# A change to a kernel

A Trainium2 kernel in raw Bass. Each change is traced through the code before it is run; then its result is given, and at the end why.

## The inputs

From the reference program:

~~~python
kernel_name = 'mk_gnn_preln_d4_gnn_r16_1cbc2b'
~~~

The reference program's inputs, by name, type and shape:

~~~text
x: float32 [3125, 160]
src: int32 [103125]
dst: int32 [103125]
edge_attr_12: float32 [103125, 12]
edge_attr_16: float32 [103125, 16]
edge_attr_32: float32 [103125, 32]
edge_attr_4: float32 [103125, 4]
node_vec1: float32 [3125, 1]
L0_gnn_W_sc0: float32 [64, 64]
L0_gnn_W_sc1: float32 [32, 32]
L0_gnn_W_l1_0: float32 [64, 64]
L0_gnn_W_l1_1: float32 [32, 32]
L0_gnn_W_fc1: float32 [12, 100]
L0_gnn_W_fc2: float32 [100, 192]
L0_gnn_W_l2_0: float32 [96, 64]
L0_gnn_W_l2_1: float32 [96, 32]
L1_gnn_W1: float32 [64, 8, 64]
L1_gnn_W2: float32 [32, 8, 64]
L1_gnn_W3: float32 [64, 8, 32]
L1_gnn_W4: float32 [32, 8, 32]
L1_gnn_Wm: float32 [160, 160]
L1_gnn_bm: float32 [160]
L1_gnn_Wu: float32 [320, 160]
L1_gnn_bu: float32 [160]
L2_gnn_Wm_ss: float32 [64, 64]
L2_gnn_Wm_vv: float32 [32, 64]
L2_gnn_Wm_sv: float32 [64, 32]
L2_gnn_Wm_vs: float32 [32, 32]
L2_gnn_Lm_s: float32 [64, 64]
L2_gnn_Lm_v: float32 [32, 32]
L2_gnn_Wu_ss: float32 [64, 64, 64]
L2_gnn_Wu_vv: float32 [32, 32, 64]
L2_gnn_Wu_sv: float32 [64, 32, 32]
L2_gnn_Wu_vs: float32 [32, 64, 32]
L2_gnn_Lu_s: float32 [64, 64]
L2_gnn_Lu_v: float32 [32, 32]
L3_gnn_gamma_s: float32 [64]
L3_gnn_beta_s: float32 [64]
L3_gnn_gamma_v: float32 [32]
L3_gnn_Ws_src: float32 [64, 64]
L3_gnn_Wv_src: float32 [32, 32]
L3_gnn_Ws_dst: float32 [64, 64]
L3_gnn_Wv_dst: float32 [32, 32]
L3_gnn_W_rbf: float32 [16, 224]
L3_gnn_W_alpha: float32 [96, 64]
L3_gnn_alpha_dot: float32 [1, 4, 16]
L3_gnn_Ws_val: float32 [96, 64]
L3_gnn_Wv_val: float32 [128, 32]
L3_gnn_Wg: float32 [64, 32]
L3_gnn_w2_ss: float32 [64]
L3_gnn_w2_sv: float32 [64]
L3_gnn_w2_vs: float32 [32]
L3_gnn_w2_vv0: float32 [32]
L3_gnn_w2_vv1: float32 [32]
L3_gnn_Ws_vlin: float32 [96, 64]
L3_gnn_Wv_vlin: float32 [128, 32]
L3_gnn_Wps: float32 [64, 64]
L3_gnn_Wpv: float32 [32, 32]
~~~

## The kernel

This version passes the check below. Parts that the changes do not touch are left out, as marked.

~~~python
import itertools
from contextlib import ExitStack
import numpy as np
import concourse.bass as bass
from concourse import mybir
ALU = mybir.AluOpType
ACT = mybir.ActivationFunctionType
AX = mybir.AxisListType
F32 = mybir.dt.float32
F16 = mybir.dt.float16
I32 = mybir.dt.int32
U32 = mybir.dt.uint32
P = 128
# ... lines 14 to 16 left out
CS, CV = 64, 32
# ... lines 18 to 36 left out
PAIR = 2
# ... lines 38 to 51 left out
D_SRC, D_LOC, D_E4, D_AGAIN, D_E12, D_E16 = 0, 1, 2, 6, 8, 20
WORDS_D = 36
PW = PAIR * WORDS_D
S_DST, S_NODE, S_LOC, S_E4, S_E32 = 0, 1, 2, 3, 7
WORDS_S = 39
# ... lines 57 to 80 left out
    def after(self, k=None):
# ... lines 82 to 87 left out
def free(ap, *dims):
    return bass.AP(ap.tensor, ap.offset, [list(ap.ap[0])] + [list(d) for d in dims])
# ... lines 90 to 136 left out
def stage_sort(nc, A, K, first_layer):
    with ExitStack() as ctx:
# ... lines 139 to 192 left out
        bins_out, cleared, zeros_written, spread = sem("bins_out"), sem("cleared"), sem("zeros_written"), sem("spread")
        with nc.Block() as block:
# ... lines 195 to 209 left out
            def _(dve):
# ... lines 211 to 215 left out
                dve.wait_ge(spread, 1)
# ... lines 217 to 342 left out
            def _(pool):
                nc.gpsimd.iota(spread_i[:, :], pattern=[[N // PAD_R, PAD_R]], base=0, channel_multiplier=0).then_inc(spread, 1)
# ... lines 345 to 376 left out
        with ExitStack() as ctx2:
# ... lines 378 to 390 left out
            with nc.Block() as block:
# ... lines 392 to 409 left out
                def _(act):
                    act.sem_inc(rows_built, 2)
                    def rows(c, k, loaded):
# ... lines 413 to 419 left out
                        nc.scalar.copy(d[:, :, D_E4:D_E4 + 4], ea4[:, k])
# ... lines 421 to 545 left out
def stage_norm(nc, K, H, tag, clear, load):
    with ExitStack() as ctx:
# ... lines 548 to 553 left out
        with nc.Block() as block:
# ... lines 555 to 571 left out
            def _(act):
                act.wait_ge(var_ready, 1)
                nc.scalar.activation(std[:, :], var[:, :], ACT.Sqrt, bias=eps[:, 0:1], scale=1.0 / D).then_inc(std_ready, 1)
def stage_project(nc, K, H, W1, W2, scale, first, second, tag):
    dests = (first,) if second is None else (first, second)
    with ExitStack() as ctx:
# ... lines 578 to 580 left out
        bank = lambda n: [ctx.enter_context(nc.psum_tensor(f"{tag}_{n}{k}", [P, 512], F32)) for k in range(2)]
# ... lines 582 to 585 left out
        with nc.Block() as block:
            @block.vector
            def _(dve):
                for b in range(NB):
                    k = b % 2
                    dve.wait_ge(projected, b + 1)
                    for n, dest in enumerate(dests):
                        to, of = dest[:, b, :], out[k][:, n * D:(n + 1) * D]
                        if scale is None:
                            ins = nc.vector.tensor_copy(to, of)
                        else:
                            ins = nc.vector.tensor_scalar(to, of, scale[:, b:b + 1], None, ALU.mult)
# ... lines 598 to 626 left out
def stage_layer0(nc, A, K):
    SIN, COS = float(np.sin(np.pi / 8)), float(np.cos(np.pi / 8))
    RN, NEF = A["L0_gnn_W_fc1"].shape[1], A["L0_gnn_W_fc1"].shape[0]
    WN = 2 * CS + 2 * CV
    MS = CS + CV
    MW = 4 * MS
    AHEAD = 4
    QUADS = -(-QUADS_D // AHEAD) * AHEAD
    with ExitStack() as ctx:
# ... lines 636 to 638 left out
        l2_0, l2_1 = sb("l2_0", [MS, CS]), sb("l2_1_by_axis", [P, 3, 3 * CV])
        bins = sb("pair_bins", [1, 10 * P // PAIR], I32)
        def node_tables(ctx2, rank):
# ... lines 642 to 651 left out
            def load_layer(sp):
# ... lines 653 to 666 left out
                for i in range(3):
                    to = slice(i * CV, (i + 1) * CV)
                    load(l2_1[to, 0, to], "L0_gnn_W_l2_1", slice(CS, MS))
# ... lines 670 to 674 left out
            def norm_and_store(dve):
# ... lines 676 to 695 left out
                o = COS * 8.0 ** -0.5 * MS ** -0.5
                scaled(l2_0[0:CS, :], o)
                scaled(l2_0[CS:MS, :], o * 3.0 ** -0.5)
# ... lines 699 to 727 left out
            def copy_turned(act):
                act.wait_ge(var_ready, 1)
                nc.scalar.activation(std[:, :], var[:, :], ACT.Sqrt, bias=eps[:, 0:1], scale=1.0 / D).then_inc(std_ready, 1)
# ... lines 731 to 740 left out
        pay = [sb(f"edge_rows{k}", [P, QUAD, WORDS_D]) for k in range(AHEAD)]
# ... lines 742 to 744 left out
        AT_S, UW, AT_DOT, AT_Y1 = 3 * CV, MS + 2 * CV, MS + 2 * CV, 2 * MS
        ON_DVE = 2
        wx = [sb(f"w_times_rows{k}", [P, QUAD, 2, UW]) for k in range(2)]
        dots = sb("dot_parts", [P, QUAD, 3, CV])
        msg = [sb(f"messages{k}", [P, QUAD, MW]) for k in range(2)]
        hot = [sb(f"node_onehot{k}", [P, QUAD, P]) for k in range(2)]
        with ExitStack() as inner:
# ... lines 752 to 763 left out
            with nc.Block() as block:
                @block.sync
                def _(sp):
                    with sp.Fori(0, ITERS + 1) as it:
                        for k in range(AHEAD):
# ... lines 769 to 773 left out
                            sp.dma_start(pay[k][:, :, :], K["rows_d"][bass.ds(at, QUAD * P), :].rearrange("(s p) w -> p s w", p=P)).then_inc(pay_in[k], 16)
                @block.gpsimd
                def _(pool):
                    with pool.Fori(0, ITERS + 1) as it:
                        for k in range(AHEAD):
                            pool.wait_ge(pay_in[k], 16 * it + 16)
                            pool.sem_inc(pool_seen, 1)
                            for s in range(QUAD):
                                pool.indirect_dma_start(xg[k][:, s, :], None, K["table0"],
                                                        bass.IndirectOffsetOnAxis(ap=pay[k][:, s, D_SRC:D_SRC + 1].bitcast(U32), axis=0)).then_inc(xg_in[k], 16)
# ... lines 784 to 786 left out
                def _(act):
                    def copy(n):
                        act.wait_ge(turned, n)
                        nc.scalar.copy(pay_t[:, :, :].rearrange("p h e -> p (h e)"), p_turn[0:PW, 0:QUAD // PAIR * P]).then_inc(turn_copied, 1)
                    def silu(n):
                        act.wait_ge(hid_done, n)
                        nc.scalar.activation(hid[:, :], p_hid[0:RN, :], ACT.Silu, scale=NEF ** -0.5).then_inc(silu_done, 1)
                    def scale(u, n):
                        act.wait_ge(wx_made, n)
                        for s in range(QUAD):
                            ins = nc.scalar.activation(msg[u % 2][:, s, 0:UW], wx[u % 2][:, s, 0, :], ACT.Copy, scale=pay[u][:, s, D_E4:D_E4 + 1])
                        for s in range(ON_DVE, QUAD):
                            for i in range(3):
                                at = AT_Y1 + CS * i
                                ins = nc.scalar.activation(msg[u % 2][:, s, at:at + CS], wx[u % 2][:, s, 1, AT_S:UW], ACT.Copy, scale=pay[u][:, s, D_E4 + 1 + i:D_E4 + 2 + i])
# ... lines 802 to 807 left out
                    scale(0, 3)
                    with act.Fori(0, ITERS) as it:
                        for u in range(AHEAD):
# ... lines 811 to 813 left out
                            scale((u + 1) % AHEAD, q + 4)
                @block.tensor
                def _(pe):
                    def turn_rows(q, u, loaded):
                        pe.wait_ge(pay_in[u], loaded)
                        pe.sem_inc(pe_seen, 1)
                        for h in range(QUAD // PAIR):
                            ins = nc.tensor.transpose(p_turn[0:PW, h * P:(h + 1) * P], pay[u][:, PAIR * h:PAIR * (h + 1), :].rearrange("p s w -> p (s w)"), K["ident"][:, :])
# ... lines 822 to 855 left out
                def _(dve):
                    bin_regs = [dve.alloc_register(f"l0_bin{h}") for h in range(AHEAD * HALVES)]
                    def messages(u, turn, loaded, sums_of=None):
                        k = u % 2
                        m, w = msg[k], wx[k]
                        y1 = lambda slots, *d: free(pay[u][:, 0, D_E4 + 1:D_E4 + 2], [WORDS_D, slots], *d)
                        dve.wait_ge(xg_in[u], loaded)
                        nc.vector.tensor_tensor(hot[k][:, :, :], free(K["iota_f"][:, 1:2], [0, QUAD], [1, P]),
                                                free(pay[u][:, 0, D_LOC:D_LOC + 1], [WORDS_D, QUAD], [0, P]), ALU.is_equal)
# ... lines 865 to 874 left out
                        nc.vector.tensor_tensor(m[:, 0:ON_DVE, AT_Y1:MW].rearrange("p s (i c) -> p s i c", i=3),
                                                free(w[:, 0, 1, AT_S:AT_S + 1], [2 * UW, ON_DVE], [0, 3], [1, CS]), y1(ON_DVE, [1, 3], [0, CS]), ALU.mult)
                        dve.wait_ge(wx_made, turn)
                        nc.vector.tensor_tensor(dots[:, :, :, :], w[:, :, 1, 0:AT_S].rearrange("p s (i c) -> p s i c", i=3), y1(QUAD, [1, 3], [0, CV]), ALU.mult).then_inc(dots_made, 1)
# ... lines 879 to 881 left out
                        nc.vector.tensor_tensor(dots[:, :, 0, :], dots[:, :, 0, :], dots[:, :, 1, :], ALU.add).then_inc(dots_added, 1)
# ... lines 883 to 885 left out
                        nc.vector.tensor_tensor(m[:, :, AT_DOT:AT_Y1], dots[:, :, 0, :], dots[:, :, 2, :], ALU.add).then_inc(msgs, 1)
# ... lines 887 to 902 left out
        with ExitStack() as inner:
# ... lines 904 to 909 left out
            with nc.Block() as block:
# ... lines 911 to 921 left out
                def _(pe):
                    def turn_block(b, k):
                        if b >= 2:
                            pe.wait_ge(copied, b - 1)
                        nc.tensor.transpose(p_t[k][0:MS, 0:P], acc[:, b, AT_S:AT_Y1], K["ident"][:, :])
# ... lines 927 to 930 left out
                    def map_block(b, k):
# ... lines 932 to 934 left out
                        nc.tensor.matmul(p_o[k][:, 0:CS], at_[k][0:MS, 0:P], l2_0[:, :], start=True, stop=True)
# ... lines 936 to 1095 left out
def stage_node_sums(nc, K, table, bins, ring_at, ready_at, free_at, base, acc_s, acc_v, edge_col, channels, blocks, outers, products, tag):
# ... lines 1097 to 1102 left out
    with ExitStack() as ctx:
# ... lines 1104 to 1106 left out
        XW = D + 1
        RW = XW + WORDS_S
        ring = sb("tile_rows", [P, RING_S * QUAD, RW])
        xp = [sb(f"pair_rows{q}", [P, QUAD, RW]) for q in range(QB)]
        xg, pay = [t[:, :, 0:XW] for t in xp], [t[:, :, XW:RW] for t in xp]
# ... lines 1112 to 1122 left out
        with nc.Block() as block:
# ... lines 1124 to 1157 left out
            def _(dve):
                regs = [dve.alloc_register(f"s_bin{channels}_{s}") for s in range(QUAD)]
                def build(it, q):
                    r = q % RING
                    dve.wait_ge(copied, it * QB + (q + 2))
                    nc.vector.tensor_tensor(loc[r][:, :], pay[q][:, :, S_NODE], base[:, bass.ds(it * BATCH_S + QUAD * q, QUAD)], ALU.subtract).then_inc(loc_done, 1)
# ... lines 1164 to 1169 left out
                    for s in range(QUAD):
                        ins = nc.vector.tensor_tensor(eh[r][:, s, 0:channels, :], free(pay[q][:, s, edge_col:edge_col + 1], [1, channels], [0, G]),
# ... lines 1172 to 1249 left out
                def copy(quad, q):
                    act.reg_load(regs, ring_at[0:1, bass.ds(quad * QUAD, QUAD)])
                    landed = act.value_load(ready_at[0:1, bass.ds(quad, 1)], min_val=1, max_val=GROUPS_S + RING_S)
                    act.wait_ge(ready, landed)
                    for s in range(QUAD):
                        at = act.snap(regs[s], min_val=0, max_val=RING_S * QUAD - 1)
                        ins = nc.scalar.copy(xp[q][:, s:s + 1, :], ring[:, bass.ds(at, 1), :])
                    ins.then_inc(copied, 1)
# ... lines 1258 to 1278 left out
        bank = lambda n: [ctx.enter_context(nc.psum_tensor(f"{tag}_{n}{k}", [P, 512], F32)) for k in range(2)]
# ... lines 1280 to 1451 left out
def stage_pair_sums(nc, K, table, bins, acc, tag):
    AHEAD, RING, BANKS, HALVES = 12, 6, 4, QUAD // PAIR
# ... lines 1454 to 1456 left out
    with ExitStack() as ctx:
        sb = lambda n, s, d=F32: ctx.enter_context(nc.sbuf_tensor(tag + "_" + n, s, d))
        sem = ctx.enter_context(Semaphores(nc))
        pay = [sb(f"edge_rows{k}", [P, QUAD, WORDS_S]) for k in range(AHEAD)]
# ... lines 1461 to 1468 left out
        with nc.Block() as block:
            @block.sync
            def _(sp):
                with sp.Fori(0, ITERS) as it:
                    for k in range(AHEAD):
# ... lines 1474 to 1478 left out
                        sp.dma_start(pay[k][:, :, :], K["rows_s"][bass.ds(at, QUAD * P), :].rearrange("(s p) w -> p s w", p=P)).then_inc(pay_in[k], 16)
            @block.gpsimd
            def _(pool):
                with pool.Fori(0, ITERS) as it:
                    for k in range(AHEAD):
# ... lines 1484 to 1487 left out
                        for s in range(QUAD):
                            pool.indirect_dma_start(xg[k][:, s, :], None, table,
                                                    bass.IndirectOffsetOnAxis(ap=pay[k][:, s, S_DST:S_DST + 1].bitcast(U32), axis=0)).then_inc(xg_in[k], 16)
# ... lines 1491 to 1493 left out
            def _(act):
                with act.Fori(0, ITERS) as it:
                    for k in range(AHEAD):
# ... lines 1497 to 1499 left out
                        for s in range(QUAD):
                            ins = nc.scalar.activation(u[r][:, s, 0:D], xg[k][:, s, 0:D], ACT.Copy, scale=pay[k][:, s, S_E4 + 3:S_E4 + 4])
# ... lines 1502 to 1520 left out
            def _(dve):
                regs = [dve.alloc_register(f"l2_bin{h}") for h in range(AHEAD * HALVES)]
                def build(k, loaded, free_at):
# ... lines 1524 to 1527 left out
                    nc.vector.tensor_tensor(hot[r][:, :, :], free(K["iota_f"][:, 1:2], [0, QUAD], [1, P]),
                                            by(pay[k][:, 0, S_LOC:S_LOC + 1], WORDS_S, [0, P]), ALU.is_equal)
                    axes = by(pay[k][:, 0, S_E4:S_E4 + 1], WORDS_S, [1, 3], [0, CV])
# ... lines 1531 to 1866 left out
HEADS, AS, AV = 4, 16, 8
HW = AS + 3 * AV + 1
NEVER = 1e30
def stage_equivariant_norm(nc, K, H, S, gs, bs, gv, gains_in, gains, load):
    with ExitStack() as ctx:
# ... lines 1872 to 1880 left out
        with nc.Block() as block:
# ... lines 1882 to 1908 left out
            def _(act):
                act.wait_ge(squares_ready, 1)
                nc.scalar.activation(var[:, :], var[:, :], ACT.Sqrt, bias=eps[:, 0:1], scale=1.0 / CS)
                nc.scalar.activation(rms[:, :], rms[:, :], ACT.Sqrt, bias=eps[:, 0:1], scale=1.0 / CV).then_inc(roots_ready, 1)
def stage_layer3(nc, A, K):
# ... lines 1914 to 1917 left out
    MS, FW, WN = CS + CV, 4 * P, 2 * CS + 3 * CV
    SW, D_E16Y = P // PAIR, WORDS_D
    LEAD, BIN_PAIRS = 3, 10 * P // PAIR
    with ExitStack() as ctx:
# ... lines 1922 to 1929 left out
        sel, apart = sb("sel", [P, HEADS, P], BF16), sb("apart", [P, P], BF16)
# ... lines 1931 to 1933 left out
        with ExitStack() as inner:
# ... lines 1935 to 1940 left out
            p_seen, head_rows = sbi("loads_seen", [1, 1]), sbi("head_rows", [P, HEADS])
# ... lines 1942 to 1956 left out
            def load_first(sp):
# ... lines 1958 to 1981 left out
                for at, rows in ((0, slice(0, MS)), (MS, slice(CS, MS))):
# ... lines 1983 to 1986 left out
            def load_rest(sp):
                third = lambda i: slice(CV * (i + 1), CV * (i + 2))
                of_s, of_v, of_x = slice(0, CS), slice(CS, MS), slice(MS, P)
                for w, n in ((w_v, "Wv_val"), (w_hv, "Wv_vlin")):
                    load(sp, w[0:CS, 0, 0:CV], W3(n)[of_s, :])
                    load(sp, w[CS:MS, 0, third(0)], W3(n)[of_v, :])
                    load(sp, w[MS:P, 0, third(1)], W3(n)[of_v, :])
# ... lines 1994 to 1998 left out
                for to, o, at, n in ((w2s, 0, 0, "w2_ss"), (w2s, 0, CS, "w2_vv0"), (w2s, 0, MS, "w2_vv0"),
                                     (w2v, 0, 0, "w2_sv"), (w2v, 0, CS, "w2_vs"), (w2v, 0, MS, "w2_vs"), (w2v, 1, 0, "w2_vs"),
# ... lines 2001 to 2009 left out
            with nc.Block() as block:
# ... lines 2011 to 2015 left out
                def _(dve):
                    v = Steps(dve, w_steps)
                    i12 = K["ident"][:, :]
                    v.link(nc.vector.tensor_tensor(head_rows[:, :], i12[:, 0:HEADS], i12[:, HEADS:2 * HEADS], ALU.add))
                    v.link(nc.vector.tensor_tensor(head_rows[:, :], head_rows[:, :], i12[:, 2 * HEADS:3 * HEADS], ALU.add))
                    v.done(nc.vector.tensor_copy(sel[:, :, :], free(head_rows[:, :], [1, HEADS], [0, P])))
# ... lines 2022 to 2043 left out
                @block.tensor
                def _(pe):
                    pe.wait_ge(w_loaded, 1)
                    nc.tensor.transpose(p_t[0:CS, 0:P], w_a[:, CS:2 * CS], K["ident"][:, :]).then_inc(w_turned, 1)
                    pe.wait_ge(w_copied, 1)
                    nc.tensor.matmul(p_g[:, 0:CV], val_t[:, :], wg[:, :], start=True, stop=True).then_inc(gated, 1)
                @block.scalar
                def _(act):
                    act.wait_ge(w_turned, 1)
                    nc.scalar.copy(val_t[:, :], p_t[0:CS, 0:P]).then_inc(w_copied, 1)
        acc, top = sb("sums", [P, NB, HEADS, HW]), sb("maxima", [P, NB, HEADS])
        with ExitStack() as inner:
            sbi = lambda n, s, d=F32: inner.enter_context(nc.sbuf_tensor("l3_" + n, s, d))
            ps = lambda n, s, d=F32: inner.enter_context(nc.psum_tensor("l3_" + n, s, d))
            semi = inner.enter_context(Semaphores(nc))
            four = lambda n, s, d=F32: [sbi(f"{n}{u}", s, d) for u in range(4)]
            two = lambda n, s, d=F32: [sbi(f"{n}{u}", s, d) for u in range(2)]
            pay, xg = four("edge_rows", [P, PAIR, SW]), four("source_rows", [P, PAIR, D])
            hot = four("node_onehot", [P, PAIR, P])
# ... lines 2063 to 2087 stand in the diff
            logits = p_a[:, 0:AT_HS].rearrange("p (s f) -> p s f", s=PAIR)
            heads_s = p_a[:, AT_HS:AT_HS + PAIR * CS].rearrange("p (s f) -> p s f", s=PAIR)
            values = p_v[:, 0:AT_SUM].rearrange("p (s f) -> p s f", s=PAIR)
            p_sum = p_v[:, AT_SUM:AT_SUM + HEADS * HW]
            pay_in = [semi(f"pay_in{u}") for u in range(4)]
            xg_in = [semi(f"xg_in{u}") for u in range(4)]
            ahead = ("rbf_scaled", "hot_made", "front_turned", "front_copied", "front_done")
            once = ("ux_made", "uv_made", "a_done", "a_scaled", "a_crossed", "msg_made", "shrunk", "dot_uv_made", "a_dots_made",
                    "leaky_made", "leaky_scaled", "spread_made", "val_summed", "b_dots_made", "head_spread_made", "head_summed",
                    "logits_done", "alphas_made", "tanh_done", "gate_made", "lsum_made", "a3_made", "a3_turned", "a3_copied", "heads_done",
                    "max_made", "drop_made", "max_gathered", "shrink_done", "ea_made", "ex_done", "sg_made", "val_made", "b_done", "z_made", "summed", "acc_done")
            twice = ("f_turned", "f_copied", "g_turned", "g_copied", "masked", "max_taken")
            rows_readers = ("rows_used", "b_scaled", "b_crossed")
            plain = ("cleared", "steps", "pool_steps", "pe_seen", "pool_seen", "sp_seen", "dve_seen")
            m = {n: semi(n) for n in ahead + once + twice + rows_readers + plain}
            credit = {n: 1 for n in once} | {n: 2 for n in twice} | {n: 3 for n in rows_readers}
            def value(name, it, u, off=0, k=None):
                per = 2 if name in twice else 1
                return it * (TURN * per) + ((u + off) * per + (per if k is None else k) + credit.get(name, 1))
            PT = 3 * P
            AT_D, AT_SV, AT_V, AT_X = CS, P, P + CS, P + CS + 3 * CV
            with nc.Block() as block:
                @block.sync
                def _(sp):
                    sp.wait_ge(m["cleared"], 1)
                    def load(it, u):
# ... lines 2114 to 2117 left out
                        sp.dma_start(pay[u][:, :, 0:WORDS_D], K["rows_d"][bass.ds(r, PAIR * P), :].rearrange("(s p) w -> p s w", p=P)).then_inc(pay_in[u], 16)
# ... lines 2119 to 2123 left out
                def _(pool):
                    TT = nc.gpsimd.tensor_tensor
                    def wait(n, v):
                        pool.wait_ge(m[n], v)
                        pool.sem_inc(m["pool_seen"], 1)
                    def gather(u, loaded):
                        pool.wait_ge(pay_in[u], loaded)
                        pool.sem_inc(m["pool_seen"], 1)
                        for s in range(PAIR):
                            pool.indirect_dma_start(xg[u][:, s, :], None, K["table0"],
                                                    bass.IndirectOffsetOnAxis(ap=pay[u][:, s, D_SRC:D_SRC + 1].bitcast(U32), axis=0)).then_inc(xg_in[u], 16)
                    def cross(v, n, w, pay_, out, done):
                        y1 = lambda i, *d: free(pay_[:, 0, D_E4 + 1 + i:D_E4 + 2 + i], [SW, PAIR], *d)
                        there, back = crossed[n], crossed_back[n]
                        v.done(TT(there[:, :, 0:2, :], w(1, 2), y1(2, [1, 2], [0, CV]), ALU.mult))
                        v.done(TT(there[:, :, 2, :], w(0, 1)[:, :, 0, :], y1(1, [0, CV]), ALU.mult))
                        v.done(TT(back[:, :, 0, :], w(2, 1)[:, :, 0, :], y1(1, [0, CV]), ALU.mult))
                        v.done(TT(back[:, :, 1:3, :], w(0, 2), y1(2, [1, 2], [0, CV]), ALU.mult))
                        v.after()
                        TT(out[:, :, AT_X:PT].rearrange("p s (i c) -> p s i c", i=3), there[:, :, :, :], back[:, :, :, :], ALU.subtract).then_inc(m[done], 1)
                    wait("cleared", 1)
                    gather(0, 16)
                    v = Steps(pool, m["pool_steps"], per=TURN * 12)
                    with pool.Fori(0, TURNS // TURN) as it:
                        v.begin(it)
                        for u in range(TURN):
                            t = lambda n, off=0, k=None: value(n, it, u, off, k)
# ... lines 2151 to 2157 stand in the diff
                            v.link(nc.gpsimd.tensor_copy(a3[:, :, 0, :], lk[:, :, :]))
                            v.link(TT(rest[:, :, 0, :], lk[:, :, :], a3[:, :, 0, :], ALU.subtract))
                            pool.sem_inc(m["pool_seen"], 1)
                            v.link(nc.gpsimd.tensor_copy(a3[:, :, 1, :], rest[:, :, 0, :]))
                            v.link(TT(rest[:, :, 1, :], rest[:, :, 0, :], a3[:, :, 1, :], ALU.subtract))
                            pool.sem_inc(m["pool_seen"], 1)
                            nc.gpsimd.tensor_copy(a3[:, :, 2, :], rest[:, :, 1, :]).then_inc(m["a3_made"], 1)
                            wait("val_made", t("val_made"))
                            nc.gpsimd.tensor_copy(axis_kept[prev % 2][:, :, :], pay[prev][:, :, D_E4 + 1:D_E4 + 4])
                            cross(v, 1, lambda i, n: val_v[:, :, i:i + n, :], pay[prev], G_[prev % 2], "b_crossed")
                        v.end()
                    pool.wait_ge(xg_in[0], (TURNS // TURN + 1) * 16 * PAIR)
                @block.tensor
                def _(pe):
                    bin_first = pe.alloc_register("l3_pe_bin_first")
                    bin_regs = [pe.alloc_register(f"l3_pe_bin{u}") for u in range(TURN)]
                    flat = lambda tile: tile.rearrange("p s w -> p (s w)")
                    def seen(n, v):
                        pe.wait_ge(m[n], v)
                        pe.sem_inc(m["pe_seen"], 1)
                    def front_turn(u):
                        for s in range(PAIR):
                            nc.tensor.transpose(p_f[:, s * P:(s + 1) * P], hot[u][:, s, :], K["ident"][:, :])
                        nc.tensor.transpose(p_f[:, 2 * P:3 * P], flat(pay[u][:, :, :]), K["ident"][:, :]).then_inc(m["front_turned"], 1)
                    def front(u, b):
                        for s in range(PAIR):
                            rows = slice(s * SW, (s + 1) * SW)
                            nc.tensor.matmul(p_r[:, s, 0:WN], pay_t[rows, :], w_rbf[rows, :], start=True, stop=True)
                        for s in range(PAIR):
                            ins = nc.tensor.matmul(p_r[:, s, AT_DST:AT_DST + D], hot_t[u][:, s * P:(s + 1) * P], tab_d[:, bass.ds(b, 1), :].rearrange("p o f -> p (o f)"), start=True, stop=True)
# ... lines 2188 to 2202 left out
                    with pe.Fori(0, TURNS // TURN) as it:
                        pe.reg_load(bin_regs, bins[0:1, bass.ds(it * TURN + (LEAD + 1), TURN)])
                        for u in range(TURN):
                            wait = lambda n, off=0, k=None: seen(n, value(n, it, u, off, k))
                            ahead_u, prev, prev2 = (u + 1) % 4, (u - 1) % 4, (u - 2) % 4
                            for n in ("a_done", "a_scaled", "a_crossed"):
                                wait(n, -1)
                            for s in range(PAIR):
                                for c in range(BLOCKS):
                                    ins = nc.tensor.transpose(p_t[:, s, c * P:(c + 1) * P], F[prev % 2][:, s, c * P:(c + 1) * P], K["ident"][:, :])
                                ins.then_inc(m["f_turned"], 1)
                            wait("max_taken", 0, 1)
                            masked(1, prev2)
                            wait("acc_done")
                            for s in range(PAIR):
                                wait("f_copied", 0, s + 1)
                                nc.tensor.matmul(logits[:, s, :], f_t[s][:, 0:P], w_a[:, :], start=True, stop=True)
                                for c in range(2):
                                    ins = nc.tensor.matmul(values[:, s, :], f_t[s][:, (c + 1) * P:(c + 2) * P], w_v[:, c, :], start=c == 0, stop=c == 1)
                            ins.then_inc(m["logits_done"], 1)
                            wait("a3_copied", -1)
                            wait("rbf_scaled")
                            wait("hot_made")
                            front_turn(ahead_u)
                            for n in ("b_done", "b_scaled", "b_crossed"):
                                wait(n, -1)
                            for s in range(PAIR):
                                for c in range(BLOCKS):
                                    ins = nc.tensor.transpose(p_t[:, s, c * P:(c + 1) * P], G_[prev2 % 2][:, s, c * P:(c + 1) * P], K["ident"][:, :])
# ... lines 2232 to 2241 stand in the diff
                                for c in range(2):
                                    ins = nc.tensor.matmul(p_t[:, s, AT_HV:AT_HV + P], g_t[s][:, (c + 1) * P:(c + 2) * P], w_hv[:, c, :], start=c == 0, stop=c == 1)
                            ins.then_inc(m["heads_done"], 1)
                            wait("front_copied")
                            wait("ea_made")
                            front(ahead_u, node_bin(bin_regs[u]))
                            wait("a3_made")
                            for s in range(PAIR):
                                ins = nc.tensor.transpose(p_a3[:, s * P:(s + 1) * P], a3[:, s, :, :].rearrange("p k h -> p (k h)"), ident_b[:, :])
                            ins.then_inc(m["a3_turned"], 1)
                            wait("val_made")
                            wait("z_made")
                            for s in range(PAIR):
                                ins = nc.tensor.matmul(p_sum, hot[prev2][:, s, :], Z[:, s, :, :].rearrange("p h c -> p (h c)"), start=s == 0, stop=s == PAIR - 1)
                            ins.then_inc(m["summed"], 1)
                            wait("a3_copied")
                            wait("max_taken")
                            masked(0, prev)
                @block.scalar
                def _(act):
# ... lines 2262 to 2266 left out
                    def rbf(u, loaded):
                        act.wait_ge(pay_in[u], loaded)
                        for s in range(PAIR):
                            ins = nc.scalar.activation(pay[u][:, s, D_E16Y:D_E16Y + 16], pay[u][:, s, D_E16:D_E16 + 16], ACT.Copy, scale=pay[u][:, s, D_E4:D_E4 + 1])
                        ins.then_inc(m["rbf_scaled"], 1)
                    act.wait_ge(m["cleared"], 1)
                    rbf(0, 16)
                    act.wait_ge(m["front_turned"], 1)
                    front(0)
                    act.wait_ge(m["front_copied"], 1)
                    front_halves(0)
                    with act.Fori(0, TURNS // TURN) as it:
                        for u in range(TURN):
                            def wait(n, off=0, k=None):
                                act.wait_ge(m[n], value(n, it, u, off, k))
                            prev = (u - 1) % 4
                            y0 = lambda s: pay[prev][:, s, D_E4:D_E4 + 1]
                            g = G_[prev % 2]
                            wait("logits_done", -1)
                            for s in range(PAIR):
                                wait("f_turned", 0, s + 1)
                                nc.scalar.copy(f_t[s][:, :], p_t[:, s, 0:PT]).then_inc(m["f_copied"], 1)
# ... lines 2289 to 2295 stand in the diff
                            nc.scalar.copy(alphas[:, :, :], logits[:, :, 0:CS]).then_inc(m["alphas_made"], 1)
                            nc.scalar.activation(th[:, :, :], logits[:, :, CS:D], ACT.Tanh, scale=0.5).then_inc(m["tanh_done"], 1)
                            wait("val_made", -1)
                            wait("tanh_done")
                            nc.scalar.add(gate[:, :, :], th[:, :, CS:MS], 1.0).then_inc(m["gate_made"], 1)
                            wait("front_turned")
                            wait("front_done", -1)
                            front((u + 1) % 4)
                            wait("heads_done", -1)
                            for s in range(PAIR):
                                wait("g_turned", 0, s + 1)
                                nc.scalar.copy(g_t[s][:, :], p_t[:, s, 0:PT]).then_inc(m["g_copied"], 1)
                            wait("ea_made")
                            wait("summed", -1)
                            nc.scalar.activation(Z[:, :, :, HW - 1], ea[:, :, :], ACT.Exp).then_inc(m["ex_done"], 1)
                            wait("drop_made")
                            nc.scalar.activation(shrink[:, :], drop[:, :], ACT.Exp).then_inc(m["shrink_done"], 1)
                            nc.scalar.add(g[:, :, AT_SV:AT_V], th[:, :, 0:CS], 1.0).then_inc(m["sg_made"], 1)
                            wait("front_copied")
                            front_halves((u + 1) % 4)
                            wait("sg_made")
                            for s in range(PAIR):
                                nc.scalar.activation(g[:, s, 0:CS], g[:, s, AT_SV:AT_V], ACT.Copy, scale=y0(s))
                            wait("a3_turned")
                            wait("masked", 0, 1)
                            nc.scalar.copy(a3_t[0:3 * HEADS, :], p_a3).then_inc(m["a3_copied"], 1)
                            wait("val_made")
                            for s in range(PAIR):
                                nc.scalar.activation(g[:, s, AT_V:AT_X], val_v[:, s, :, :].rearrange("p i c -> p (i c)"), ACT.Copy, scale=y0(s))
                                ins = nc.scalar.activation(g[:, s, MS:P], val_v[:, s, 2, :], ACT.Copy, scale=pay[prev][:, s, D_E4 + 3:D_E4 + 4])
                            ins.then_inc(m["b_scaled"], 1)
                @block.vector
                def _(dve):
                    v = Steps(dve, m["steps"])
                    for group in (pay, xg, hot, hot_t, hot_tb, F, G_, logit, axis_kept, (a3, Z, acc, shrink, mn, ea, drop)):
                        for tile in group:
                            nc.vector.memset(tile[...], 0.0)
                    nc.vector.memset(a3_t[:, :], 0.0)
                    nc.vector.memset(p_m[:, :, :], -NEVER)
                    nc.vector.memset(p_v[:, :], 0.0)
                    v.done(nc.vector.memset(top[:, :, :], -NEVER))
                    v.after()
                    for n, c in credit.items():
                        dve.sem_inc(m[n], c)
                    dve.sem_inc(m["cleared"], 1)
                    bin_regs = [dve.alloc_register(f"l3_bin{u}") for u in range(TURN + 1)]
# ... lines 2342 to 2347 stand in the diff
                           free(pay[u][:, 0, D_LOC:D_LOC + 1], [SW, PAIR], [0, P]), ALU.is_equal).then_inc(m["hot_made"], 1)
                    onehot(0, 16)
                    with dve.Fori(0, TURNS // TURN) as it:
                        dve.reg_load(bin_regs, bins[0:1, bass.ds(it * TURN, TURN + 1)])
                        for u in range(TURN):
                            def wait(n, off=0, k=None):
                                dve.wait_ge(m[n], value(n, it, u, off, k))
                            prev = (u - 1) % 4
                            be, bc = (dve.snap(r, min_val=0, max_val=NB - 1) for r in bin_regs[u:u + 2])
                            acc_b = acc[:, bass.ds(be, 1), :, :].rearrange("p o h c -> p (o h) c")
                            top_b = top[:, bass.ds(bc, 1), :].rearrange("p o h -> p (o h)")
                            wait("shrink_done", -1)
                            wait("acc_done", -1)
                            TT(acc_b, acc_b, free(shrink[:, :], [1, HEADS], [0, HW]), ALU.mult).then_inc(m["shrunk"], 1)
                            wait("front_done", -1)
                            dve.wait_ge(xg_in[u], it * (16 * PAIR) + 16 * PAIR)
                            TT(msg[:, :, :], p_r[:, :, AT_DST:AT_DST + D], xg[u][:, :, :], ALU.add).then_inc(m["msg_made"], 1)
                            wait("summed", -1)
                            wait("shrunk")
                            TT(acc_b, acc_b, p_sum.rearrange("p (h c) -> p h c", h=HEADS), ALU.add).then_inc(m["acc_done"], 1)
                            wait("masked", -1, 2)
                            nc.vector.tensor_reduce(qm[:, 0:2], p_m[:, :, :], AX.X, ALU.max).then_inc(m["max_taken"], 1)
                            onehot((u + 1) % 4, it * 16 + 16 * ((u + 1) // 4 + 1))
                            wait("f_turned", -1)
                            wait("a_crossed", -1)
                            wait("a_scaled", -1)
                            wait("msg_made")
# ... lines 2375 to 2391 stand in the diff
                            TT(drop[:, :], top_b, mn[:, :], ALU.subtract).then_inc(m["drop_made"], 1)
# ... lines 2393 to 2406 stand in the diff
                            wait("b_scaled", -1)
# ... lines 2408 to 2414 stand in the diff
                            wait("g_turned", -1)
                            wait("val_made")
                            TT(dots[:, :, :, :], val_v[:, :, 0:2, :], y1(prev, [1, 2], [0, CV]), ALU.mult).then_inc(m["b_dots_made"], 1)
                            wait("b_dots_made")
                            dve.sem_inc(m["rows_used"], 1)
                            TT(g[:, :, AT_D:MS], dots[:, :, 0, :], dots[:, :, 1, :], ALU.add).then_inc(m["b_done"], 1)
                            wait("ex_done")
                            wait("heads_done")
                            head_v = p_t[:, :, AT_HV:AT_HV + P]
                            old = axis_kept[u % 2]
                            TT(head_spread[:, :, :, :], free(p_t[:, 0, AT_HV:AT_HV + 1], [512, PAIR], [0, 3], [1, CV]),
# ... lines 2426 to 2435 stand in the diff
            sbi = lambda n, s, d=F32: inner.enter_context(nc.sbuf_tensor("l3_" + n, s, d))
            semi = inner.enter_context(Semaphores(nc))
            den, agg, upd = sbi("weight_sums", [P, NB, HEADS]), sbi("head_means", [P, NB, D]), sbi("update", [P, NB, D])
            steps, x_done = semi("steps"), semi("x_done")
            with nc.Block() as block:
                @block.vector
                def _(dve):
                    v = Steps(dve, steps)
                    v.link(nc.vector.tensor_scalar(den[:, :, :], acc[:, :, :, HW - 1], 1e-16, None, ALU.add))
                    v.link(nc.vector.reciprocal(den[:, :, :], den[:, :, :]))
                    for h in range(HEADS):
                        over = lambda n: free(den[:, 0, h:h + 1], [HEADS, NB], [0, n])
                        v.done(nc.vector.tensor_tensor(agg[:, :, h * AS:(h + 1) * AS], acc[:, :, h, 0:AS], over(AS), ALU.mult))
                        for i in range(3):
                            c = CS + CV * i + h * AV
                            v.done(nc.vector.tensor_tensor(agg[:, :, c:c + AV], acc[:, :, h, AS + AV * i:AS + AV * (i + 1)], over(AV), ALU.mult))
                    v.after()
            stage_project(nc, K, agg, wp1, wp2, None, upd, None, "l3q")
            with nc.Block() as block:
# ... lines 2455 to 2481 left out
~~~

## The check

Each version is built for the chip and then run in the instruction-level simulator with its race detector on. The run must end, and the outputs must be finite and agree with the reference within bounds. A version can fail by a data race, a semaphore race, a deadlock, NaN or inf, wrong values, a read of memory that it has not written, or a refusal by the build. The simulator fills memory that was never written with NaN and refuses most reads of bytes that still belong to an earlier tile. The race detector takes semaphore waits and drains, with what follows from them, as order. Queue order serves between TensorE's matmuls and transposes, except in the row-tile case below; on another engine it does not order a compute instruction's write after an earlier compute instruction's read, whatever the distance. It also counts as data races, when nothing orders them, two engines on one PSUM bank and 32-partition quadrant, reads included; two matmuls from different row tiles of one tiling mode into one bank and quadrant; and two Pool instructions in which different Q7 cores both read or both write the same 16 partitions, the cores being counted from each operand's start partition. A wait on an engine's compute instruction covers its earlier compute instructions. Most reads of SBUF or PSUM bytes last written under another tensor's name are refused, padding included.

## Change 1, to the kernel above

~~~diff
--- before.py
+++ after.py
@@ -2063,25 +2063,28 @@
             hot_t, hot_tb = four("onehot_turned", [P, PAIR * P]), four("onehot_turned_b", [P, PAIR * P], BF16)
             pay_t = sbi("edge_rows_turned", [P, P])
             msg = sbi("message", [P, PAIR, D])
-            uv = sbi("weighted_v", [P, PAIR, 2, 3, CV])
+            ux = sbi("weighted_v", [P, PAIR, 3, CV])
             F, G_ = two("product1", [P, PAIR, 3 * P]), two("product2", [P, PAIR, 3 * P])
             f_t, g_t = two("product1_turned", [P, 3 * P]), two("product2_turned", [P, 3 * P])
             dots = sbi("dot_parts", [P, PAIR, 2, CV])
             crossed, crossed_back = two("crossed", [P, PAIR, 3, CV]), two("crossed_back", [P, PAIR, 3, CV])
             th, gate = sbi("half_tanh", [P, PAIR, MS]), sbi("twice_gate", [P, PAIR, CV])
-            spread, val_sum, val_v = sbi("spread", [P, PAIR, 3, CV]), sbi("val_sum", [P, PAIR, 3, CV]), sbi("val_v", [P, PAIR, 3, CV])
-            head_spread, head_sum = sbi("head_spread", [P, PAIR, 3, CV]), sbi("head_sum", [P, PAIR, 3, CV])
+            spread, val_v = sbi("spread", [P, PAIR, 3, CV]), sbi("val_v", [P, PAIR, 3, CV])
+            head_spread = sbi("head_spread", [P, PAIR, 3, CV])
             axis_kept = two("axis_kept", [P, PAIR, 3])
             alphas, leaky = sbi("alphas", [P, PAIR, CS]), sbi("leaky", [P, PAIR, CS])
             logit = two("logits_kept", [P, PAIR, HEADS])
             rest = sbi("rest", [P, PAIR, 2, HEADS])
             a3, a3_t = sbi("logit_parts", [P, PAIR, 3, HEADS], BF16), sbi("logit_parts_turned", [P, PAIR * P], BF16)
-            qm, mn, drop, shrink = (sbi(n, [P, HEADS]) for n in ("pair_max", "new_max", "max_step", "shrink"))
+            mn, drop, shrink = (sbi(n, [P, HEADS]) for n in ("new_max", "max_step", "shrink"))
             ea, Z = sbi("weight_logits", [P, PAIR, HEADS]), sbi("weighted", [P, PAIR, HEADS, HW])
             p_f = ps("p_front", [P, 512])
             p_a3 = p_f[0:3 * HEADS, 3 * P:4 * P].bitcast(BF16)
             p_r = ps("p_front_rows", [P, PAIR, 512])
             AT_DST, AT_MAX = WN, WN + D
+            AT_UV = AT_MAX + HEADS
+            uv = p_r[:, :, AT_UV:AT_UV + 3 * CV].rearrange("p s (i c) -> p s i c", i=3)
+            qm = p_r[:, 0, 512 - HEADS:512]
             p_t = ps("p_turn_heads_v", [P, PAIR, 512])
             p_a, p_v, p_m = ps("p_logits_heads_s", [P, 512]), ps("p_values_sums", [P, 512]), ps("p_max", [P, 2, PAIR * P])
             BLOCKS, AT_HV, AT_HS, AT_SUM = 3, 3 * P, PAIR * D, PAIR * P
@@ -2151,7 +2154,7 @@
                             prev = (u - 1) % 4
                             gather((u + 1) % 4, it * 16 + 16 * ((u + 1) // 4 + 1))
                             wait("ux_made", t("ux_made"))
-                            cross(v, 0, lambda i, n: uv[:, :, 1, i:i + n, :], pay[u], F[u % 2], "a_crossed")
+                            cross(v, 0, lambda i, n: ux[:, :, i:i + n, :], pay[u], F[u % 2], "a_crossed")
                             lk = logit[prev % 2]
                             wait("lsum_made", t("lsum_made"))
                             wait("a3_turned", t("a3_turned", -1))
@@ -2232,10 +2235,12 @@
                                 ins.then_inc(m["g_turned"], 1)
                             wait("max_made")
                             wait("uv_made")
+                            wait("a_scaled")
                             for s in range(PAIR):
                                 ins = nc.tensor.matmul(p_r[:, s, AT_MAX:AT_MAX + HEADS], hot_t[prev2][:, s * P:(s + 1) * P], mn[:, :], start=True, stop=True)
                             ins.then_inc(m["max_gathered"], 1)
                             wait("tanh_done")
+                            wait("leaky_made")
                             for s in range(PAIR):
                                 wait("g_copied", 0, s + 1)
                                 nc.tensor.matmul(heads_s[:, s, :], g_t[s][:, 0:P], w_hs[:, :], start=True, stop=True)
@@ -2289,7 +2294,7 @@
                             rbf((u + 1) % 4, it * 16 + 16 * ((u + 1) // 4 + 1))
                             wait("dot_uv_made")
                             for s in range(PAIR):
-                                ins = nc.scalar.activation(F[u % 2][:, s, MS:P], uv[:, s, 0, 2, :], ACT.Copy, scale=pay[u][:, s, D_E4 + 3:D_E4 + 4])
+                                ins = nc.scalar.activation(F[u % 2][:, s, MS:P], uv[:, s, 2, :], ACT.Copy, scale=pay[u][:, s, D_E4 + 3:D_E4 + 4])
                             ins.then_inc(m["a_scaled"], 1)
                             wait("logits_done")
                             wait("lsum_made", -1)
@@ -2342,6 +2347,7 @@
                     TT = nc.vector.tensor_tensor
                     y1 = lambda q, *d: free(pay[q][:, 0, D_E4 + 1:D_E4 + 2], [SW, PAIR], *d)
                     by_axis = lambda ap: ap.rearrange("p s (i c) -> p s i c", i=3)
+                    val_sum = by_axis(values[:, :, CV:P])
                     def onehot(u, loaded):
                         dve.wait_ge(pay_in[u], loaded)
                         TT(hot[u][:, :, :], free(K["iota_f"][:, 1:2], [0, PAIR], [1, P]),
@@ -2375,17 +2381,17 @@
                             f, g = F[u % 2], G_[prev % 2]
                             msg_v = by_axis(msg[:, :, CS:D])
                             weight = lambda a: free(p_r[:, 0, 2 * CS + CV * a:2 * CS + CV * a + 1], [512, PAIR], [0, 3], [1, CV])
-                            TT(uv[:, :, 1, :, :], weight(2), msg_v, ALU.mult).then_inc(m["ux_made"], 1)
-                            TT(uv[:, :, 0, :, :], weight(1), msg_v, ALU.mult).then_inc(m["dot_uv_made"], 1)
+                            TT(ux[:, :, :, :], weight(2), msg_v, ALU.mult).then_inc(m["ux_made"], 1)
+                            TT(uv[:, :, :, :], weight(1), msg_v, ALU.mult).then_inc(m["dot_uv_made"], 1)
                             TT(f[:, :, AT_SV:AT_V], p_r[:, :, CS:2 * CS], msg[:, :, 0:CS], ALU.mult)
                             TT(by_axis(f[:, :, AT_V:AT_X]), weight(0), msg_v, ALU.mult)
                             TT(f[:, :, 0:CS], p_r[:, :, 0:CS], msg[:, :, 0:CS], ALU.mult).then_inc(m["uv_made"], 1)
                             wait("masked", 0, 1)
                             nc.vector.tensor_reduce(qm[:, 2:4], p_m[:, :, :], AX.X, ALU.max).then_inc(m["max_taken"], 1)
                             wait("dot_uv_made")
-                            TT(dots[:, :, :, :], uv[:, :, 0, 0:2, :], y1(u, [1, 2], [0, CV]), ALU.mult).then_inc(m["a_dots_made"], 1)
+                            TT(dots[:, :, :, :], uv[:, :, 0:2, :], y1(u, [1, 2], [0, CV]), ALU.mult).then_inc(m["a_dots_made"], 1)
                             wait("max_taken")
-                            TT(mn[:, :], top_b, qm[:, :], ALU.max).then_inc(m["max_made"], 1)
+                            TT(mn[:, :], top_b, qm, ALU.max).then_inc(m["max_made"], 1)
                             wait("a_dots_made")
                             TT(f[:, :, AT_D:MS], dots[:, :, 0, :], dots[:, :, 1, :], ALU.add).then_inc(m["a_done"], 1)
                             wait("max_made")
@@ -2393,14 +2399,14 @@
                             wait("logits_done")
                             TT(spread[:, :, :, :], free(p_v[:, 0:1], [P, PAIR], [0, 3], [1, CV]), y1(prev, [1, 3], [0, CV]), ALU.mult).then_inc(m["spread_made"], 1)
                             wait("alphas_made")
-                            nc.vector.scalar_tensor_tensor(leaky[:, :, :], alphas[:, :, :], 0.2, alphas[:, :, :], ALU.mult, ALU.max).then_inc(m["leaky_made"], 1)
+                            nc.vector.scalar_tensor_tensor(leaky[:, :, :], logits[:, :, 0:CS], 0.2, alphas[:, :, :], ALU.mult, ALU.max).then_inc(m["leaky_made"], 1)
                             wait("drop_made")
                             dve.sem_inc(m["dve_seen"], 1)
                             nc.vector.tensor_copy(top_b, mn[:, :])
                             wait("leaky_made")
                             TT(leaky[:, :, :], leaky[:, :, :], free(alpha_dot[:, :], [0, PAIR], [1, CS]), ALU.mult).then_inc(m["leaky_scaled"], 1)
                             wait("spread_made")
-                            TT(val_sum[:, :, :, :], by_axis(values[:, :, CV:P]), spread[:, :, :, :], ALU.add).then_inc(m["val_summed"], 1)
+                            TT(val_sum, by_axis(values[:, :, CV:P]), spread[:, :, :, :], ALU.add).then_inc(m["val_summed"], 1)
                             wait("a3_made", -1)
                             wait("leaky_scaled")
                             nc.vector.tensor_reduce(logit[prev % 2][:, :, :], leaky[:, :, :].rearrange("p s (h c) -> p s h c", h=HEADS), AX.X, ALU.add).then_inc(m["lsum_made"], 1)
@@ -2408,7 +2414,7 @@
                             wait("b_crossed", -1)
                             wait("gate_made")
                             wait("val_summed")
-                            TT(val_v[:, :, :, :], val_sum[:, :, :, :], free(gate[:, 0, 0:1], [CV, PAIR], [0, 3], [1, CV]), ALU.mult).then_inc(m["val_made"], 1)
+                            TT(val_v[:, :, :, :], val_sum, free(gate[:, 0, 0:1], [CV, PAIR], [0, 3], [1, CV]), ALU.mult).then_inc(m["val_made"], 1)
                             wait("max_gathered")
                             wait("ex_done", -1)
                             TT(ea[:, :, :], logit[u % 2][:, :, :], p_r[:, :, AT_MAX:AT_MAX + HEADS], ALU.subtract).then_inc(m["ea_made"], 1)
@@ -2426,10 +2432,10 @@
                                free(old[:, 0, 0:1], [3, PAIR], [1, 3], [0, CV]), ALU.mult).then_inc(m["head_spread_made"], 1)
                             TT(Z[:, :, :, 0:AS], heads_s.rearrange("p s (h c) -> p s h c", h=HEADS), free(Z[:, 0, 0, HW - 1:HW], [HEADS * HW, PAIR], [HW, HEADS], [0, AS]), ALU.mult)
                             wait("head_spread_made")
-                            TT(head_sum[:, :, :, :], by_axis(head_v[:, :, CV:P]), head_spread[:, :, :, :], ALU.add).then_inc(m["head_summed"], 1)
+                            TT(by_axis(head_v[:, :, CV:P]), by_axis(head_v[:, :, CV:P]), head_spread[:, :, :, :], ALU.add).then_inc(m["head_summed"], 1)
                             wait("head_summed")
                             for s in range(PAIR):
-                                ins = TT(Z[:, s, :, AS:HW - 1].rearrange("p h (j c) -> p h j c", c=AV), head_sum[:, s, :, :].rearrange("p j (h c) -> p h j c", c=AV),
+                                ins = TT(Z[:, s, :, AS:HW - 1].rearrange("p h (j c) -> p h j c", c=AV), head_v[:, s, CV:P].rearrange("p (j h c) -> p h j c", j=3, c=AV),
                                          free(Z[:, s, 0, HW - 1:HW], [HW, HEADS], [0, 3], [0, AV]), ALU.mult)
                             ins.then_inc(m["z_made"], 1)
         with ExitStack() as inner:
~~~

### Trace

1. The hunks, in the diff's order.
- Tiles: the SBUF tile `uv` [P,PAIR,2,3,CV] becomes SBUF `ux` [P,PAIR,3,CV]. `val_sum`, `head_sum` and the SBUF `qm` go. `uv` and `qm` become views of PSUM tensor `p_r`.
- Pool: `cross` reads `ux` instead of `uv[:, :, 1, ...]`.
- TensorE: `wait("a_scaled")` is added before the max gather, and `wait("leaky_made")` before the head matmuls.
- ScalarE: the `a_scaled` activation reads the PSUM `uv`.
- VectorE, lambdas: `val_sum` is a view of `values`, in `p_v`.
- VectorE, product 1: `ux`, `uv`, `dots` and `mn` use the new places.
- VectorE, leaky: the first operand is now `logits[:, :, 0:CS]` (PSUM `p_a`), and `val_sum` is added in place.
- VectorE, `val_v`: reads PSUM `val_sum`.
- VectorE, heads: the sum goes in place into `head_v` (`p_t`), and `Z` reads it there.

2. Sizes. D = 64 + 96 = 160 and WN = 128 + 96 = 224, so `AT_DST` = 224, `AT_MAX` = 384 and `AT_UV` = 388. `uv` takes columns 388 to 483 of each s, and `qm` takes 508 to 511 of s = 0. `p_r` has 512 fp32 per s, which is one 2 KiB bank each. The front matmuls write columns 0:224 and 224:384, and the gather writes 384:388. No columns overlap and all stay in range. SBUF use shrinks.

3. Operand legality. The Trainium skill's PSUM page says that a VectorE instruction may take at most one tensor input from PSUM, and that PSUM writes need a 4-byte dtype.
- `uv` = `weight(1)` (PSUM) × `msg_v` (SBUF).
- `dots` = `uv` (PSUM) × `y1` (SBUF).
- `mn` = `top_b` (SBUF), `qm` (PSUM).
- `leaky` = `logits` (PSUM), `alphas` (SBUF).
- `val_sum` = `values` (PSUM) + `spread` (SBUF), and `val_v` = `val_sum` (PSUM) × `gate` (SBUF).
- The head sum takes `head_v` (PSUM) and `head_spread` (SBUF), and `Z` takes `head_v` (PSUM) and `Z` (SBUF).
Each has one PSUM input, and every PSUM output is fp32. Pool touches only `ux`, which is in SBUF. All are legal.

4. First writes. `uv` is written under `dot_uv_made` before both of its readers. `qm[:, 0:2]` and `qm[:, 2:4]` are both reduced before `wait("max_taken")` and the `mn` read. `val_sum` is written over bytes that TensorE filled before `logits_done`. No unwritten bytes are read.

5. The semaphore value for ScalarE's read. For a `once` name, `value` gives it·TURN + (u + off) + 1 + credit 1. For it = 0, u = 0 that is 2: the credit of 1 plus one increment, the one from this turn's `dot_uv_made`. For u = 1 it is 3. In a later trip, it·TURN + u + 2 again names exactly that turn's increment. The wait therefore covers DVE work up to the `dot_uv_made` instruction and nothing later.

6. Question: which VectorE accesses to `p_r` can run beside ScalarE's read of `uv`? ScalarE, after `wait("dot_uv_made")`, runs for s = 0 and 1 `activation(F[u % 2][:, s, MS:P], uv[:, s, 2, :], ...)`, which reads columns 452:484 of both `p_r` banks on all 128 partitions. VectorE, directly after the instruction that posts `dot_uv_made`, runs
`TT(f[:, :, AT_SV:AT_V], p_r[:, :, CS:2 * CS], ...)`, then `weight(0)`, then `p_r[:, :, 0:CS]`. All three read the same two banks on all quadrants, with no wait in front of them.

7. Could another line order them? It would take a VectorE wait on `a_scaled` of this turn, or a ScalarE wait on `uv_made` or on a later VectorE increment of this turn, direct or through another engine. VectorE's `wait("a_scaled", -1)` stands before `ux_made` and names the turn before. The printed ScalarE waits before the read are `logits_done` −1, `f_turned`, the `pay_in` wait inside `rbf`, and `dot_uv_made`. `f_turned` follows TensorE's waits on `a_done`, `a_scaled` and `a_crossed` with −1, so it says nothing about this turn's products. Nothing orders the pair. The columns are disjoint, but the PSUM page says to guard by bank and quadrant, reads against reads included. Before the change `uv` was in SBUF, so this pair touched no common bank. This is a PSUM bank conflict, present from the first turn.

8. More of the same place: `nc.vector.tensor_reduce(qm[:, 2:4], ...)` writes the s = 0 bank, and the `dots` product reads `uv` in both banks. VectorE's waits there are `masked`, `dot_uv_made` and `max_taken`, none of which covers `a_scaled` of this turn. These also stand unordered against the ScalarE read.

9. Leaky. ScalarE runs `copy(alphas, logits[:, :, 0:CS])` with `alphas_made`, then `activation(th, logits[:, :, CS:D], ACT.Tanh)`, which reads bank `p_a`. VectorE waits only for `alphas_made` and then reads `logits[:, :, 0:CS]`, also in `p_a`. The tanh comes after that increment, and VectorE does not wait for `tanh_done`. This is a second bank conflict, of two reads. The later TensorE write into `heads_s` of the same bank is held by `tanh_done` and the added `leaky_made`.

10. TensorE against the new `p_r` accesses. The gather waits for `max_made`, `uv_made` and now `a_scaled`, so ScalarE's read and VectorE's `qm` read have ended. `a_done` posts after the `dots` read; that read precedes `mn` on VectorE, and `max_made` covers it. The front matmuls wait for `ea_made`, later still. VectorE's first `qm` reduce follows `wait("front_done", -1)`. This side closes.

11. `val_sum` in `p_v`. TensorE's `p_sum` matmuls wait for `val_made`, which follows `val_sum`'s last read. The head sum in `p_t` is read before `z_made`; the next turn's turned blocks wait on `a_done` −1 and others of the previous turn, and before overwriting `p_t` the printed TensorE order has already passed `wait("z_made")`. Both close.

12. Could the added waits deadlock? `a_scaled` needs `dot_uv_made` and `f_turned`, both posted before TensorE reaches the wait. `leaky_made` needs `logits_done`, `alphas_made` and VectorE's preceding `max_made` and `a_done` waits. None depends on the gather or on the head matmuls of this turn. No cycle is seen.

13. Weighing. Operands, ranges, first writes and the new waits hold. The unordered pairs of steps 6 to 9 do not depend on a schedule, since no chain of waits joins them in any turn. The forecast is that the race detector reports a PSUM bank conflict first, most likely ScalarE's `uv` read against VectorE's `p_r` reads in the first turn.

Verdict before the run: it fails with a data race (chance of passing: 4 in 100).

### Result

The version failed with a data race.

~~~text
PsumBankConflict: PSUM bank conflict (core 0): Activation READ(l3_p_front_rows) and the earlier DVE READ(l3_p_front_rows) both use PSUM bank 1, partitions 0-31, and nothing orders them: the earlier instruction is DVE instruction #13396 and engine Activation is only synchronized with DVE instructions through #13393.
Prior Instruction I-14011 : DVE TensorTensor out=[dt.float32@l3_product10_set:[[768, 128], [384, 2], [1, 64]]] in=[dt.float32@l3_p_front_rows_set:[[1024, 128], [512, 2], [1, 64]], dt.float32@l3_message_set:[[320, 128], [160, 2], [1, 64]]] op=AluOpType.mult  update:S[uv_made_24]++1
Current Instruction I-13664 : ACT Activation wait:S[dot_uv_made_24]>=R[Activation_tmp_13661] out=[dt.float32@l3_product10_set+96:[[768, 128], [1, 32]]] in=[dt.float32@l3_p_front_rows_set+452:[[1024, 128], [1, 32]], 0, dt.float32@l3_edge_rows0_set+5:[[128, 128], [1, 1]], 0] func=ActivationFunctionType.Copy 
~~~

## Trying a fix

Steps 6 and 7 found it: ACT I-13664 knows DVE through #13393, while I-14011, #13396, posts `uv_made` from bank 1. A repair must hold ScalarE until `uv_made`, and can hold VectorE's `qm[:, 2:4]` until `a_scaled` (step 8), and `leaky` until `tanh_done` (step 9).

~~~diff
--- before.py
+++ after.py
@@ -2293,5 +2293,5 @@
                                 nc.scalar.copy(f_t[s][:, :], p_t[:, s, 0:PT]).then_inc(m["f_copied"], 1)
                             rbf((u + 1) % 4, it * 16 + 16 * ((u + 1) // 4 + 1))
-                            wait("dot_uv_made")
+                            wait("uv_made")
                             for s in range(PAIR):
                                 ins = nc.scalar.activation(F[u % 2][:, s, MS:P], uv[:, s, 2, :], ACT.Copy, scale=pay[u][:, s, D_E4 + 3:D_E4 + 4])
@@ -2388,4 +2388,5 @@
                             TT(f[:, :, 0:CS], p_r[:, :, 0:CS], msg[:, :, 0:CS], ALU.mult).then_inc(m["uv_made"], 1)
                             wait("masked", 0, 1)
+                            wait("a_scaled")
                             nc.vector.tensor_reduce(qm[:, 2:4], p_m[:, :, :], AX.X, ALU.max).then_inc(m["max_taken"], 1)
                             wait("dot_uv_made")
@@ -2400,4 +2401,5 @@
                             TT(spread[:, :, :, :], free(p_v[:, 0:1], [P, PAIR], [0, 3], [1, CV]), y1(prev, [1, 3], [0, CV]), ALU.mult).then_inc(m["spread_made"], 1)
                             wait("alphas_made")
+                            wait("tanh_done")
                             nc.vector.scalar_tensor_tensor(leaky[:, :, :], logits[:, :, 0:CS], 0.2, alphas[:, :, :], ALU.mult, ALU.max).then_inc(m["leaky_made"], 1)
                             wait("drop_made")
~~~

ScalarE's `uv` reads now fall between VectorE's last product and its `qm[:, 2:4]` write, and tanh ends before `leaky` reads `p_a`. The risk is a cycle: VectorE now waits within the turn for `a_scaled`, which needs `f_turned`, the same `pay_in` count that `onehot` has met, and `uv_made`, all posted without later VectorE work. No increment changes. A conflict that the first message hid is the remaining risk, and a small one. Chance of passing: 88 in 100.

The patched version passed the check.

The run confirms that the patched version passes all the rules of the check; it was not run on a chip. The patch cures the fault by real order and keeps the PSUM views. It gives up ScalarE's overlap with the products and the `qm` reduce, and the leaky product's with the tanh. "A repair must hold ScalarE until `uv_made`" is too strong: by the printed order, a VectorE `wait("a_scaled")` between the instruction that posts `dot_uv_made` and the three products after it would also serve, as step 7 says; that form was not run. No hunk was tested alone.

## Why change 1 failed

The deciding rule is the check's, repeated by the message and by the Trainium skill's PSUM page: two engines on one bank and quadrant need order, reads included, disjoint columns or not. Before the change the same VectorE reads of `p_r` stood, but ScalarE read `uv` from SBUF.

A chip would be harmed where the two overlap: the page measures ScalarE-read against VectorE-read raising `PSUM_COLLISION`, with mostly wrong data for the readers.

The trace in hindsight. The forecast was right, and steps 6 and 7 decided it. One detail of step 12 is false: VectorE has no wait on `a_done` before the leaky product; it waits on `a_dots_made`, and posts `a_done` itself. Its finding of no deadlock does not depend on this, and the patched version, which keeps both added TensorE waits, ran to its end.

Step 8's further pairs (`qm[:, 2:4]`, `dots`) were not run alone; its view of `masked` rests on a body that is left out. Step 9's second conflict, the tanh read against the leaky read in `p_a`, was not run alone either. The patched version orders all of them, by VectorE's waits for `a_scaled` and `tanh_done`, so its pass does not show which of them the detector would have reported.

To carry over. When an SBUF tile becomes a view of a PSUM bank, list every access of another engine to that bank and quadrant, reads and disjoint columns included. Check that each such pair is ordered, from either side: a wait on the producing instruction covers that engine's earlier instructions, but none of its later ones in the same bank and quadrant.
